# A change to a kernel

A Trainium2 kernel in raw Bass. Each change is traced through the code before it is run; then its result is given, and at the end why.

## The inputs

From the reference program:

~~~python
kernel_name = 'mk_gnn_preln_d4_gnn_r16_9cd523'
~~~

The reference program's inputs, by name, type and shape:

~~~text
x: float32 [625, 512]
src: int32 [20000]
dst: int32 [20000]
edge_weight: float32 [20000]
node_vec1: float32 [625, 1]
L0_gnn_W_conv: float32 [512, 128]
L0_gnn_b_conv: float32 [128]
L0_gnn_W_lin: float32 [128, 512]
L0_gnn_b_lin: float32 [512]
L1_gnn_W_l: float32 [512, 512]
L1_gnn_W_r: float32 [512, 512]
L1_gnn_b: float32 [512]
L2_gnn_f_w1: float32 [64, 16]
L2_gnn_f_b1: float32 [16]
L2_gnn_f_w2: float32 [16, 16]
L2_gnn_f_b2: float32 [16]
L2_gnn_s1_w: float32 [4, 16, 512]
L2_gnn_s1_b: float32 [4, 512]
L2_gnn_b1_w: float32 [4, 16, 512]
L2_gnn_b1_b: float32 [4, 512]
L2_gnn_wq: float32 [4, 512, 512]
L2_gnn_bq: float32 [4, 512]
L2_gnn_wk: float32 [4, 512, 512]
L2_gnn_bk: float32 [4, 512]
L2_gnn_wv: float32 [4, 512, 512]
L2_gnn_bv: float32 [4, 512]
L2_gnn_wo: float32 [4, 512, 512]
L2_gnn_bo: float32 [4, 512]
L2_gnn_s2_w: float32 [4, 16, 512]
L2_gnn_s2_b: float32 [4, 512]
L2_gnn_b2_w: float32 [4, 16, 512]
L2_gnn_b2_b: float32 [4, 512]
L2_gnn_m_w1: float32 [4, 512, 512]
L2_gnn_m_b1: float32 [4, 512]
L2_gnn_m_w2: float32 [4, 512, 512]
L2_gnn_m_b2: float32 [4, 512]
L3_gnn_W_f: float32 [512, 4, 64]
L3_gnn_att_src_f: float32 [4, 64]
L3_gnn_att_dst_f: float32 [4, 64]
L3_gnn_bias_f: float32 [256]
L3_gnn_W_b: float32 [512, 4, 64]
L3_gnn_att_src_b: float32 [4, 64]
L3_gnn_att_dst_b: float32 [4, 64]
L3_gnn_bias_b: float32 [256]
L3_gnn_W_fuse: float32 [512, 512]
L3_gnn_b_fuse: float32 [512]
L3_gnn_bn_gamma: float32 [512]
L3_gnn_bn_beta: float32 [512]
~~~

## The kernel

This version passes the check below. Parts that the changes do not touch are left out, as marked.

~~~python
from contextlib import ExitStack
import numpy as np
import concourse.bass as bass
from concourse import mybir
F32 = mybir.dt.float32
F32R = mybir.dt.float32r
BF16 = mybir.dt.bfloat16
F16 = mybir.dt.float16
I32 = mybir.dt.int32
ALU = mybir.AluOpType
ACT = mybir.ActivationFunctionType
AX = mybir.AxisListType
P = 128
N = 625
NT = (N + P - 1) // P
NP = NT * P
TAIL = N - (NT - 1) * P
HALF = NP // 2
D = 512
KT = D // P
E = 20000
GROUP = 512
CH = GROUP // P
NG = (E + GROUP - 1) // GROUP
ELAST = E - (NG - 1) * GROUP
WIN = 40
PASS_MUL = 2 ** 16 // WIN + 1
assert all((i * PASS_MUL) >> 16 == i // WIN for i in range(NP + 1))
HOT = 4
assert NG % HOT == 0 and NT * 2 * WIN <= 512
ACCW = NP + WIN
BLOCKS = 4
HEADS = 4
DH = D // HEADS
L3H = 4
L3C = D // (2 * L3H)
NJ = 2 * L3H
NF = 32
C16 = 16
EPS = 1e-5
NOEDGE = -1e30
RING = 6
STAGE = 2
LAG = 3
PRE_BIG = ["src", "w", "base", "dst"] + [f"l0_{t}" for t in range(NT)] + ["z1", "cond", "hall"]
MID_BIG = ["degw", "degc", "agg"] + [f"l1_{t}" for t in range(NT)]
def norm_order(ln):
    return [f"c{ln}_0", f"c{ln}_1", f"t{ln}_0", f"c{ln}_2", f"t{ln}_1", f"c{ln}_3", f"t{ln}_2",
            f"c{ln}_4", f"t{ln}_3", f"t{ln}_4"]
def attention_order(scores_first):
    steps = []
    for k in range(HEADS * NT + LAG):
        scores = [("S", k)] if k < HEADS * NT else []
        kk = k - LAG
        turned = [("PV", kk // NT - 1)] if kk >= NT and kk % NT == 0 else []
        turned += [("T", kk)] if kk >= 0 else []
        steps += scores + turned if scores_first else turned + scores
    return steps + [("PV", HEADS - 1)]
ATT = attention_order(True)
ATT_ACT = attention_order(False)
IN_HEADS = (4, 6, 8, 10)
BLOCK_BIG = (norm_order(0) + [f"q{h}" for h in range(HEADS)] + [f"k{h}" for h in range(HEADS)]
             + [f"v{t}" for t in range(NT)] + [f"{a}{b}" for a, b in ATT] + norm_order(1)
             + [f"m{o}" for o in range(KT)])
L3_BIG = ([f"l3_{t}" for t in range(NT)] + [f"mt{t}" for t in range(NT)] + ["as"]
          + [f"am{j}" for j in range(NJ)] + ["vt"]
          + ["vb0"] + sum([[f"vb{j + 1}", f"va{j}"] if j < NJ - 1 else [f"va{j}"] for j in range(NJ)], [])
          + ["rec"] + [f"rb{k}" for k in range(KT)] + [f"f{o}" for o in range(KT)])
PRE_ROW = ["vec", "brow"] + [f"o{t}" for t in range(NT)]
MID_ROW = [f"z{t}" for t in range(NT)] + sum([[f"r{t}", f"a{t}"] for t in range(NT)], [])
BLOCK_ROW = [f"wo{t}" for t in range(NT)] + [f"m2_{t}" for t in range(NT)]
L3_ROW = [f"H{t}" for t in range(NT)] + sum([[f"P{j}a", f"P{j}b"] for j in range(NJ)], []) + [f"y{t}" for t in range(NT)]
NBIG, NROW = 3, 2
ROW_SPLIT = (3 * P, NP - 3 * P)
NE = 4
assert PRE_BIG.index("hall") == len(PRE_BIG) - 1 and PRE_BIG.index("hall") % NBIG == 2
BIG0 = {n: i for i, n in enumerate(PRE_BIG + MID_BIG)}
BIGB = len(BIG0)
BIGBLK = {n: BIGB + i for i, n in enumerate(BLOCK_BIG)}
BIG3 = {n: BIGB + BLOCKS * len(BLOCK_BIG) + i for i, n in enumerate(L3_BIG)}
ROW0 = {n: i for i, n in enumerate(PRE_ROW + MID_ROW)}
ROWB = len(ROW0)
ROWBLK = {n: ROWB + i for i, n in enumerate(BLOCK_ROW)}
ROW3 = {n: ROWB + BLOCKS * len(BLOCK_ROW) + i for i, n in enumerate(L3_ROW)}
assert len(BLOCK_BIG) % NBIG == 0 and len(BLOCK_ROW) % NROW == 0
Q_CONV, Q_LIN, Q_L, Q_R = 0, 1, 2, 2 + KT
RING_BLK = 2 + 2 * KT
PERBLK = 6 * KT
F_LOADS = 3 + 2 * 4
VECS = 3 * BLOCKS * KT + 4 * KT + 1
RING_L3 = RING_BLK + BLOCKS * PERBLK
S_COND = RING_BLK
S_BLK = S_COND + 4
S_PERBLK = PERBLK + 4
S_L3 = S_BLK + BLOCKS * S_PERBLK
assert PERBLK % RING == 0 and S_PERBLK % STAGE == 0
WQ, WK, WV, WO, W1, W2 = (KT * i for i in range(6))
LN_L1, LN_IN, LN_BLK = NT, 2 * NT, 3 * NT
LN_L3 = LN_BLK + NT + BLOCKS * 2 * NT
XN_L3 = LN_BLK + BLOCKS * 2 * NT
def wide(ap640):
    return ap640.rearrange("p (h n) -> p h n", h=2)
def build(nc, a, out):
    ctx = ExitStack()
    with ctx:
        def sb(name, shape, dt):
            return ctx.enter_context(nc.sbuf_tensor(name, shape, dt))
        def sem(name):
            return ctx.enter_context(nc.semaphore(name))
# ... lines 110 to 120 left out
        bias = sb("bias", [P, 3, D], F32)
# ... lines 122 to 162 left out
        yT = arena3[:, 0:2 * KT * NP].rearrange("p (s k n) -> p s k n", s=2, k=KT)
# ... lines 164 to 167 left out
        vrow = arena2[:, :].rearrange("p (s k n) -> p s k n", s=2, k=NT)
# ... lines 169 to 181 left out
        vbuf = acc[:, 6 * NP + 2 * D:6 * NP + 4 * D].rearrange("p (b n) -> p b n", b=2)
# ... lines 183 to 198 left out
        psum = ctx.enter_context(nc.psum_tensor("psum", [P, 2 * NBIG + NROW, D], F32))
        big = [psum[:, 2 * i:2 * i + 2, :] for i in range(NBIG)]
        row = [psum[:, 2 * NBIG + i, :] for i in range(NROW)]
        den_col = psum[:, 2 * NBIG + 1, D - NT * NJ:D]
        def bwide(u):
            return big[u % NBIG][:, :, 0:HALF]
        def bflat(u):
            return big[u % NBIG][:, :, :].rearrange("p h n -> p (h n)")[:, 0:NP]
        def scat(b):
            return big[b // 2][:, b % 2, 0:NT * 2 * WIN]
        def brow(u):
            return row[u % NROW][:, :]
        big_full = sem("big_full")
        big_read = sem("big_read")
        row_full = sem("row_full")
        row_read = sem("row_read")
        raw_ld = [sem(f"raw_ld{i}") for i in range(STAGE)]
        split_done = sem("split_done")
# ... lines 217 to 224 left out
        bias_ld = sem("bias_ld")
# ... lines 226 to 251 left out
        st_up = sem("st_up")
# ... lines 253 to 262 left out
        xb_up = sem("xb_up")
# ... lines 264 to 271 left out
        vhi_up = sem("vhi_up")
        vlo_up = sem("vlo_up")
# ... lines 274 to 307 left out
        def ld_count(n):
            dmas = {S_COND + i: 5 for i in range(4)}
            for b in range(BLOCKS):
                dmas |= {S_BLK + b * S_PERBLK + PERBLK + i: 5 for i in range(4)}
            return sum(16 * dmas.get(i, 1) for i in range(n % STAGE, n + 1, STAGE))
        LD_PERBLK = ld_count(S_BLK + S_PERBLK) - ld_count(S_BLK)
        def ringpart(m):
            return ringw[:, m % RING, 0, :], ringw[:, m % RING, 1, :]
        def wait_apart(eng, semaphore, value):
            eng.wait_ge(semaphore, value)
            if not isinstance(value, int):
                eng.nop(nofuse=True)
        block = ctx.enter_context(nc.Block())
        def item_used(eng, n):
            j, st = divmod(n, NT)
            if st < NT - 1:
                eng.wait_ge(p_used, j * (NT - 1) + st + 1)
            else:
                eng.wait_ge(row_full, ROW3[f"P{j}b"] + 1)
        def pool_l3(g, rstd_of, rest):
            def item(i):
                rest(S_L3 + i, ringpart(RING_L3 + i))
# ... lines 330 to 353 left out
            def item(i):
                high(S_L3 + i, ringpart(RING_L3 + i)[0])
# ... lines 356 to 377 left out
            def rows_high(name, rows):
                act.wait_ge(big_full, BIG3[name] + 1)
                act.activation(l3rows[0:rows, 0, :], bflat(BIG3[name])[0:rows, :], ACT.Copy).then_inc(l3hi_up, 1)
            def sums(j):
                mine, other = (j % 2) * L3C, (1 - j % 2) * L3C
                act.wait_ge(row_full, ROW3[f"P{j}b"] + 1)
                if j >= 2:
                    act.wait_ge(den_full, j - 1)
                for h in range(2):
                    act.activation(den_row[h][other:other + 1], brow(ROW3[f"P{j}{'ab'[h]}"])[other:other + 1, 0:ROW_SPLIT[h]], ACT.Copy).then_inc(den_up, 1)
                for h in range(2):
                    act.activation(comb[mine:mine + L3C, j // 2, h * ROW_SPLIT[0]:h * ROW_SPLIT[0] + ROW_SPLIT[h]],
                                   brow(ROW3[f"P{j}{'ab'[h]}"])[mine:mine + L3C, 0:ROW_SPLIT[h]], ACT.Copy).then_inc(row_read, 1)
# ... lines 391 to 393 left out
            def comb_high(k):
                act.wait_ge(big_read, BIG3[f"rb{k}"] + 1)
                act.activation(combT[:, 0, k, :], comb[:, k, :], ACT.Identity, bias=l3col[:, 0, k:k + 1]).then_inc(comb_hi_up, 1)
# ... lines 397 to 419 left out
                    def weight(k):
                        return [r[:, (k % 2) * w:(k % 2 + 1) * w] for r in ringpart(RING_L3 + 2 * d + k // 2)]
# ... lines 422 to 437 left out
            def spread(u, i, n):
                free_big(pe, u)
                pick = l3pick[0:n, i:i + 1].broadcast_to([n, P])
                wide_mm(pe, u, [(pick, l3rows[0:n, part, :]) for part in range(2)]).then_inc(big_full, 1)
# ... lines 442 to 451 left out
            def den_turn(j):
                at = (1 - j % 2) * L3C
                pe.wait_ge(den_up, 2 * j + 2)
                pe.wait_ge(row_read, ROW3[f"P{j}b"] + 1)
                for t in range(NT):
                    h, c = (0, t * P) if t < 3 else (1, t * P - ROW_SPLIT[0])
                    ins = pe.matmul(den_col[:, t * NJ + j:t * NJ + j + 1], den_row[h][at:at + 1, c:c + P], ident[at:at + 1, at:at + 1],
                                    start=True, stop=True, skip_group_check=True)
                ins.then_inc(den_full, 1)
# ... lines 461 to 526 left out
            def rows_rest(name, rows, nth):
                u = BIG3[name]
                dve.wait_ge(big_read, u)
                dve.wait_ge(l3hi_up, nth)
                dve.tensor_tensor(l3rows[0:rows, 1, :], bflat(u)[0:rows, :], f32(l3rows[0:rows, 0, :]), ALU.subtract).then_inc(big_read, 1)
# ... lines 532 to 551 left out
            def comb_rest(k):
                dve.wait_ge(comb_hi_up, k + 1)
                dve.scalar_tensor_tensor(combT[:, 1, k, :], comb[:, k, :], l3col[:, 0, k:k + 1], f32(combT[:, 0, k, :]),
                                         ALU.add, ALU.subtract).then_inc(comb_lo_up, 1)
            def second_branch(j):
                u = BIG3[f"vb{j}"]
                dve.wait_ge(big_full, u + 1)
                if j >= 2:
                    dve.wait_ge(big_read, BIG3[f"va{j - 2}"] + 1)
                dve.tensor_copy(wide(vbrow[j % 2]), bwide(u)).then_inc(big_read, 1)
# ... lines 562 to 608 left out
        def finish(sp):
            for t in range(NT):
                sp.wait_ge(row_read, ROW3[f"y{t}"] + 1)
                rows = TAIL if t == NT - 1 else P
                sp.dma_start(out[t * P:t * P + rows, :], x[0:rows, t, :]).then_inc(stored, 16)
            sp.wait_ge(stored, 16 * NT)
        @block.sync
        def _(sp):
# ... lines 617 to 628 left out
            def stage(n, src, it=0):
                if n >= STAGE:
                    sp.wait_ge(split_done, n - STAGE + 1 + it * S_PERBLK)
                to = raw[:, n % STAGE, :]
                if len(src.shape) == 3:
                    to = to.rearrange("p (k c) -> p k c", k=src.shape[1])
                sp.dma_start(to, src).then_inc(raw_ld[n % STAGE], 16)
            def stage_cond(n, w, b, it=0):
                sp.wait_ge(split_done, n - STAGE + 1 + it * S_PERBLK)
                for i in range(4):
                    sp.dma_start(raw[32 * i:32 * i + C16, n % STAGE, :], w).then_inc(raw_ld[n % STAGE], 16)
                sp.dma_start(raw[C16:P:32, n % STAGE, :], b.unsqueeze(0).broadcast_to([4, D])).then_inc(raw_ld[n % STAGE], 16)
            def columns(w, h):
                return w[:, h * P:(h + 1) * P].rearrange("(k p) c -> p k c", p=P)
# ... lines 643 to 656 left out
            assert v0 == VECS
            sp.dma_start(bias[:, 0, :], a["L0_gnn_b_lin"].partition_broadcast(P)).then_inc(col_ld, 16)
            sp.dma_start(bias[:, 1, :], a["L1_gnn_b"].partition_broadcast(P)).then_inc(col_ld, 16)
            for k in range(KT):
                stage(Q_L + k, a["L1_gnn_W_l"][k * P:(k + 1) * P, :])
            for k in range(KT):
                stage(Q_R + k, a["L1_gnn_W_r"][k * P:(k + 1) * P, :])
            with sp.Fori(0, BLOCKS) as it:
                for i, (w, b) in enumerate(conds):
                    stage_cond(S_COND + i, w[it], b[it], it)
                for q in (WQ, WK, WV, WO, W1, W2):
                    for i in range(KT):
                        src = columns(by_col[q][it], i) if q in by_col else by_row[q][it][i * P:(i + 1) * P, :]
                        stage(S_BLK + q + i, src, it)
            for i, (w, b) in enumerate(conds):
                stage_cond(S_L3 - 4 + i, w[BLOCKS - 1], b[BLOCKS - 1])
            for i, w in enumerate((a["L3_gnn_W_f"], a["L3_gnn_W_b"])):
# ... lines 674 to 678 left out
        def pool_l2(g, rstd_of, rest, rest_cond):
# ... lines 680 to 687 left out
            with g.Fori(0, BLOCKS) as it:
                def rests(q, first, last):
                    for i in range(first, last):
                        rest(S_BLK + q + i, ringpart(RING_BLK + q + i), it)
                def add_bias(ln, t, b):
                    g.wait_ge(xn_up, LN_BLK + it * 2 * NT + ln * NT + t + 1)
                    g.tensor_tensor(z[:, t, :], z[:, t, :], bias[:, b, :], ALU.add).then_inc(xb_up, 1)
                rests(WQ, 2, KT)
                rests(WK, 0, 2)
                g.wait_ge(bias_ld, 48 * it + 48)
                for t in range(NT):
                    add_bias(0, t, 1)
                rests(WK, 2, KT)
                rests(WV, 0, KT)
                rests(WO, 0, 2)
                for t in range(NT):
                    g.wait_ge(vhi_up, it * NT + t + 1)
                    g.tensor_tensor(vrow[:, 1, t, :], vbuf[:, t % 2, :], vrow[:, 0, t, :].bitcast(F32), ALU.subtract).then_inc(vlo_up, 1)
                for k in range(HEADS * NT):
                    wait_apart(g, rden_up, it * HEADS * NT + k + 1)
                    g.tensor_scalar(pbuf[:, k % 4, :], pbuf[:, k % 4, :], rden[:, k:k + 1], flag[:, 1, k % NT:k % NT + 1],
                                    ALU.mult, ALU.mult).then_inc(pn_up, 1)
                    if k in IN_HEADS:
                        i = IN_HEADS.index(k)
                        rests(WO if i < 2 else W1, (i + 2) % KT, (i + 2) % KT + 1)
                for t in range(NT):
                    rstd_of(LN_BLK + it * 2 * NT + NT + t, t)
                rests(W1, 2, KT)
                for t in range(NT):
                    add_bias(1, t, 2)
                    if t in (1, 2):
# ... lines 719 to 729 left out
        def _(g):
            own = [0]
            def step(ins):
                own[0] += 1
                ins.then_inc(gstep, 1)
                g.wait_ge(gstep, own[0])
# ... lines 736 to 758 left out
            def rstd_of(i, slot):
                wait_apart(g, aggr_up, i + 1)
                g.tensor_scalar(veps[:, slot:slot + 1], mv[:, slot, 1:2], EPS, 1.0, ALU.add, ALU.mult).then_inc(eps_up, 1)
                g.wait_ge(eps_up, i + 1)
                g.tensor_tensor(rstd[:, slot:slot + 1], veps[:, slot:slot + 1], half[:, 0:1], ALU.pow).then_inc(rstd_up, 1)
            def rest(n, to, it=0):
                g.wait_ge(shi_up, n + 1 + it * S_PERBLK)
                g.tensor_tensor(to[1], raw[:, n % STAGE, :], to[0].bitcast(F32), ALU.subtract).then_inc(split_done, 1)
# ... lines 767 to 803 left out
            for t in range(NT):
                g.wait_ge(xn_up, t + 1)
                g.wait_ge(row_read, ROW0["brow"] + 1)
                g.tensor_tensor(x[:, t, :], x[:, t, :], bias[:, 0, :], ALU.add).then_inc(xb_up, 1)
            for m in range(4, RING + 1):
                rest(m, ringpart(m))
# ... lines 810 to 815 left out
        def act_l2(act, high):
            with act.Fori(0, BLOCKS) as it:
                nb, nr = it * len(BLOCK_BIG), it * len(BLOCK_ROW)
                def highs(q, first, last):
                    for i in range(first, last):
                        high(S_BLK + q + i, ringpart(RING_BLK + q + i)[0], it)
                def turned(ln, t):
                    u = BIGBLK[f"t{ln}_{t}"]
                    act.wait_ge(big_full, u + nb + 1)
                    act.activation(yT[:, 0, :, t * P:(t + 1) * P], bflat(u)[:, 0:D].rearrange("p (k n) -> p k n", k=KT),
                                   ACT.Copy).then_inc(yhi_up, 1)
                act.wait_ge(row_read, ROWB + nr)
                for i, b in enumerate(("bv", "bo", "m_b2")):
                    act.dma_start(bias[:, i, :], a["L2_gnn_" + b][it].partition_broadcast(P)).then_inc(bias_ld, 16)
                for t in range(NT):
                    if t < 4:
                        highs((WQ, WK)[t // 2], (t + 2) % KT, (t + 2) % KT + 1)
                    turned(0, t)
                for i, to in enumerate((qT, kT)):
                    for h in range(HEADS):
                        u = BIGBLK["qk"[i] + str(h)]
                        act.wait_ge(big_full, u + nb + 1)
                        act.activation(wide(to[:, 0, h, :]), bwide(u), ACT.Identity,
                                       bias=bqk[:, i, bass.ds(it * KT + h, 1)]).then_inc(qkhi_up, 1)
                        n = i * HEADS + h + 2
                        highs((WK, WV, WO)[n // KT], n % KT, n % KT + 1)
                for t in range(NT):
                    act.wait_ge(big_read, BIGBLK[f"v{t}"] + nb + 1)
                    act.activation(vrow[:, 0, t, :], vbuf[:, t % 2, :], ACT.Copy).then_inc(vhi_up, 1)
                for what, k in ATT_ACT:
                    if what == "S":
                        act.wait_ge(big_read, BIGBLK[f"S{k}"] + nb + 1)
                        act.activation(pbuf[:, k % 4, :], pbuf[:, k % 4, :], ACT.Exp, bias=nsmax[:, k:k + 1],
                                       scale=-1.0, accum_out=den[:, k:k + 1]).then_inc(exp_up, 1)
                        if k in IN_HEADS:
                            i = IN_HEADS.index(k)
                            highs(WO if i < 2 else W1, (i + 2) % KT, (i + 2) % KT + 1)
                    elif what == "T":
                        u = BIGBLK[f"T{k}"]
                        act.wait_ge(big_full, u + nb + 1)
                        act.activation(pT[:, 0, :, (k % NT) * P:(k % NT + 1) * P], bflat(u).rearrange("p (k n) -> p k n", k=NT),
                                       ACT.Copy).then_inc(phi_up, 1)
                    else:
                        u = BIGBLK[f"PV{k}"]
                        act.wait_ge(big_full, u + nb + 1)
                        act.activation(wide(qT[:, 0, k, :]), bwide(u), ACT.Copy).then_inc(ohi_up, 1)
                for t in range(NT):
                    turned(1, t)
                    if t == 2:
                        act.wait_ge(row_full, ROWBLK["wo4"] + nr + 1)
                    if t >= 2:
                        highs((W1, W1, W2)[t - 2], (2, 3, 0)[t - 2], (3, 4, 1)[t - 2])
                highs(W2, 1, 2)
                for o in range(KT):
                    act.wait_ge(big_read, BIGBLK[f"m{o}"] + nb + 1)
                    act.activation(kT[:, 0, o, :], rbuf[:, o % 2, :], ACT.Copy).then_inc(hhi_up, 1)
                    if o < 2:
                        highs(W2, 2 + o, 3 + o)
# ... lines 874 to 879 left out
        def _(act):
            def high(n, to, it=0):
                act.wait_ge(raw_ld[n % STAGE], ld_count(n) + it * LD_PERBLK)
                act.activation(to, raw[:, n % STAGE, :], ACT.Copy).then_inc(shi_up, 1)
            act.wait_ge(const1, 4)
            act.dma_start(tmp64[0][:, 0:N], a["node_vec1"].rearrange("n o -> o n").broadcast_to([2 * NF, N])).then_inc(f_ld, 16)
# ... lines 886 to 894 left out
            def turned_relu(u, i, t):
                act.wait_ge(big_full, u + 1)
                act.activation(yT[:, 0, :, t * P:(t + 1) * P], bflat(u)[:, 0:D].rearrange("p (k n) -> p k n", k=KT),
                               ACT.Relu).then_inc(yhi_up, 1)
# ... lines 899 to 951 left out
        def wide_mm(pe, u, terms):
            for i, (l, r) in enumerate(terms):
                for h in range(2):
                    ins = pe.matmul(big[u % NBIG][:, h, 0:HALF], l, r[:, h * HALF:(h + 1) * HALF],
                                    start=(i == 0), stop=(i == len(terms) - 1))
            return ins
        def row_mm(pe, to, terms):
            for i, (l, r) in enumerate(terms):
                ins = pe.matmul(to, l, r, start=(i == 0), stop=(i == len(terms) - 1))
            return ins
        def parts(l, r):
            return [(l[0], r[0]), (l[0], r[1]), (l[1], r[0])]
        def free_big(pe, u, it=0):
            if u >= NBIG:
                pe.wait_ge(big_read, u - NBIG + 1 + it)
        def free_row(pe, u, it=0):
            if u >= NROW:
                pe.wait_ge(row_read, u - NROW + 1 + it)
        def turn(pe, u, src, n):
            for k in range(n):
                ins = pe.transpose(bflat(u)[:, k * P:(k + 1) * P], src[:, k * P:(k + 1) * P], ident[:, :])
            return ins
        def wcol(m, k):
            return [w[:, k * P:(k + 1) * P] for w in ringpart(m)]
        def tile_of(t2, k, t):
            return [t2[:, s, k, t * P:(t + 1) * P] for s in range(2)]
        def both(t2, k):
            return [t2[:, s, k, :] for s in range(2)]
        def pe_l2(pe):
            pe.wait_ge(condT_up, 2)
            with pe.Fori(0, BLOCKS) as it:
                nb, nr, ns = it * len(BLOCK_BIG), it * len(BLOCK_ROW), it * S_PERBLK
                def cond(ln, t):
                    u = BIGBLK[f"c{ln}_{t}"]
                    free_big(pe, u, nb)
                    if t == 0:
                        pe.wait_ge(split_done, S_COND + 2 * ln + 2 + ns)
                    for i in range(2):
                        ins = pe.matmul(big[u % NBIG][:, i, :], condT[:, t * P:(t + 1) * P], condw[:, 2 * ln + i, :], start=True, stop=True)
                    ins.then_inc(big_full, 1)
                def turn_y(ln, t):
                    u = BIGBLK[f"t{ln}_{t}"]
                    free_big(pe, u, nb)
                    pe.wait_ge(big_read, BIGBLK[f"c{ln}_{t}"] + nb + 1)
                    turn(pe, u, ybuf[:, t % 2, :], KT).then_inc(big_full, 1)
                for n in norm_order(0):
                    (cond if n[0] == "c" else turn_y)(0, int(n[3]))
                pe.wait_ge(big_read, BIGBLK["t0_4"] + nb + 1)
                for i in range(2):
                    for h in range(HEADS):
                        u = BIGBLK["qk"[i] + str(h)]
                        free_big(pe, u, nb)
                        q = (WQ, WK)[i] + h
                        pe.wait_ge(split_done, S_BLK + q + 1 + ns)
                        wide_mm(pe, u, sum([parts(wcol(RING_BLK + q, k), both(yT, k)) for k in range(KT)], [])).then_inc(big_full, 1)
                pe.wait_ge(split_done, S_BLK + WV + KT + ns)
                for t in range(NT):
                    u = BIGBLK[f"v{t}"]
                    free_big(pe, u, nb)
                    row_mm(pe, big[u % NBIG][:, 0, :], sum([parts(tile_of(yT, k, t), ringpart(RING_BLK + WV + k)) for k in range(KT)], [])).then_inc(big_full, 1)
                for what, k in ATT:
                    u = BIGBLK[f"{what}{k}"]
                    free_big(pe, u, nb)
                    if what == "S":
                        h, t = k // NT, k % NT
                        pe.wait_ge(big_read, BIGBLK[f"k{h}"] + nb + 1)
                        wide_mm(pe, u, parts(tile_of(qT, h, t), both(kT, h))).then_inc(big_full, 1)
                    elif what == "T":
                        pe.wait_ge(pn_up, it * HEADS * NT + k + 1)
                        turn(pe, u, pbuf[:, k % 4, :], NT).then_inc(big_full, 1)
                    else:
                        pe.wait_ge(big_read, BIGBLK[f"T{k * NT + NT - 1}"] + nb + 1)
                        pe.wait_ge(vlo_up, (it + 1) * NT)
                        wide_mm(pe, u, sum([parts([vrow[:, s, st, k * DH:(k + 1) * DH] for s in range(2)], both(pT, st))
                                            for st in range(NT)], [])).then_inc(big_full, 1)
                pe.wait_ge(big_read, BIGBLK["PV3"] + nb + 1)
                pe.wait_ge(split_done, S_BLK + WO + KT + ns)
                def out_row(t):
                    u = ROWBLK[f"wo{t}"]
                    free_row(pe, u, nr)
                    row_mm(pe, brow(u)[:, :], sum([parts(tile_of(qT, h, t), ringpart(RING_BLK + WO + h)) for h in range(HEADS)], [])).then_inc(row_full, 1)
                out_row(0)
                rows = 1
                for n in norm_order(1):
# ... lines 1036 to 1038 left out
                    (cond if n[0] == "c" else turn_y)(1, int(n[3]))
                pe.wait_ge(big_read, BIGBLK["t1_4"] + nb + 1)
                for o in range(KT):
                    u = BIGBLK[f"m{o}"]
                    free_big(pe, u, nb)
                    pe.wait_ge(split_done, S_BLK + W1 + o + 1 + ns)
                    wide_mm(pe, u, sum([parts(wcol(RING_BLK + W1 + o, k), both(yT, k)) for k in range(KT)], [])).then_inc(big_full, 1)
                pe.wait_ge(hlo_up, (it + 1) * KT)
                pe.wait_ge(split_done, S_BLK + W2 + KT + ns)
                for t in range(NT):
                    u = ROWBLK[f"m2_{t}"]
                    free_row(pe, u, nr)
                    row_mm(pe, brow(u)[:, :], sum([parts(tile_of(kT, k, t), ringpart(RING_BLK + W2 + k)) for k in range(KT)], [])).then_inc(row_full, 1)
        @block.tensor
        def _(pe):
# ... lines 1054 to 1068 left out
            def turn_norm(u, i, t):
                free_big(pe, u)
                pe.wait_ge(xn_up, i + 1)
                turn(pe, u, xn[:, t % 2, :], KT).then_inc(big_full, 1)
# ... lines 1073 to 1075 left out
            pe.wait_ge(vec_ld, 16 * 9)
            pe.transpose(brow(u)[:, 0:VECS], vec[:, :], ident[0:VECS, 0:VECS]).then_inc(row_full, 1)
            u = BIG0["z1"]
            free_big(pe, u)
# ... lines 1080 to 1159 left out
        def dve_l2(dve, tile_stats, normalise, f32):
            dve.wait_ge(mask_up, NT)
            for t in range(NT):
# ... lines 1163 to 1165 left out
                dve.wait_ge(xn_up, LN_IN + t + 1)
                dve.tensor_scalar(z[:, t, :], xn[:, t % 2, :], 0.0, None, ALU.max).then_inc(z_up, 1)
                dve.wait_ge(z_up, t + 1)
                tile_stats(LN_BLK + t, NT + t, z[:, t, :])
            with dve.Fori(0, BLOCKS) as it:
                nb, nr = it * len(BLOCK_BIG), it * len(BLOCK_ROW)
                def scaled(ln, t):
                    i = LN_BLK + it * 2 * NT + ln * NT + t
                    normalise(i, i, (NT + ln * NT + t) % (2 * NT), z[:, t, :], t)
                    u = BIGBLK[f"c{ln}_{t}"]
                    dve.wait_ge(big_full, u + nb + 1)
                    dve.wait_ge(xn_up, i + 1)
                    if t >= 2:
                        dve.wait_ge(big_full, BIGBLK[f"t{ln}_{t - 2}"] + nb + 1)
                    dve.scalar_tensor_tensor(ybuf[:, t % 2, :], big[u % NBIG][:, 0, :], 1.0, xn[:, t % 2, :],
                                             ALU.add, ALU.mult).then_inc(y1_up, 1)
                    dve.wait_ge(y1_up, it * 2 * NT + ln * NT + t + 1)
                    dve.tensor_tensor(ybuf[:, t % 2, :], big[u % NBIG][:, 1, :], ybuf[:, t % 2, :], ALU.add).then_inc(big_read, 1)
                def turned_rest(ln, t):
                    u = BIGBLK[f"t{ln}_{t}"]
                    dve.wait_ge(yhi_up, 2 * NT + it * 2 * NT + ln * NT + t + 1)
                    dve.tensor_tensor(yT[:, 1, :, t * P:(t + 1) * P], bflat(u)[:, 0:D].rearrange("p (k n) -> p k n", k=KT),
                                      f32(yT[:, 0, :, t * P:(t + 1) * P]), ALU.subtract).then_inc(big_read, 1)
                def residual(name, t, xb, i, slot):
                    u = ROWBLK[f"{name}{t}"]
                    dve.wait_ge(row_full, u + nr + 1)
                    dve.wait_ge(xb_up, xb)
                    dve.tensor_tensor(z[:, t, :], brow(u)[:, :], z[:, t, :], ALU.add).then_inc(row_read, 1)
                    dve.wait_ge(row_read, u + nr + 1)
                    tile_stats(i, slot, z[:, t, :])
                for n in norm_order(0):
                    (scaled if n[0] == "c" else turned_rest)(0, int(n[3]))
                for i, to in enumerate((qT, kT)):
                    for h in range(HEADS):
                        u = BIGBLK["qk"[i] + str(h)]
                        dve.wait_ge(qkhi_up, it * 2 * HEADS + i * HEADS + h + 1)
                        dve.scalar_tensor_tensor(wide(to[:, 1, h, :]), bwide(u), bqk[:, i, bass.ds(it * KT + h, 1)],
                                                 wide(f32(to[:, 0, h, :])), ALU.add, ALU.subtract).then_inc(big_read, 1)
                for t in range(NT):
                    u = BIGBLK[f"v{t}"]
                    dve.wait_ge(bias_ld, 48 * it + 48)
                    dve.wait_ge(big_full, u + nb + 1)
                    if t >= 2:
                        dve.wait_ge(vlo_up, it * NT + t - 1)
                    dve.tensor_tensor(vbuf[:, t % 2, :], big[u % NBIG][:, 0, :], bias[:, 0, :], ALU.add).then_inc(big_read, 1)
                heads = it * HEADS * NT
                for what, k in ATT + [("last", 0)]:
                    if what == "S":
                        u = BIGBLK[f"S{k}"]
                        t = k % NT
                        if k >= 4:
                            dve.wait_ge(big_full, BIGBLK[f"T{k - 4}"] + nb + 1)
                        wait_apart(dve, big_full, u + nb + 1)
                        dve.tensor_tensor_reduce(wide(pbuf[:, k % 4, :]), bwide(u), wide(mask[:, t, :]), -DH ** -0.5, 3e38,
                                                 ALU.add, ALU.min, nsmax[:, k:k + 1]).then_inc(big_read, 1)
# ... lines 1221 to 1240 left out
                for o in range(KT + 1):
                    if o < KT:
                        u = BIGBLK[f"m{o}"]
                        dve.wait_ge(big_full, u + nb + 1)
                        if o >= 2:
                            dve.wait_ge(hlo_up, it * KT + o - 1)
                        dve.tensor_scalar(wide(rbuf[:, o % 2, :]), bwide(u), bqk[:, 2, bass.ds(it * KT + o, 1)], 0.0,
                                          ALU.add, ALU.max).then_inc(big_read, 1)
                    if o >= 1:
                        dve.wait_ge(hhi_up, it * KT + o)
                        dve.tensor_tensor(kT[:, 1, o - 1, :], rbuf[:, (o - 1) % 2, :], f32(kT[:, 0, o - 1, :]), ALU.subtract).then_inc(hlo_up, 1)
                for t in range(NT):
                    residual("m2_", t, xb + NT + t, LN_BLK + (it + 1) * 2 * NT + t, NT + t)
            for t in range(NT):
                dve.tensor_tensor(x[:, t, :], x[:, t, :], z[:, t, :], ALU.add).then_inc(x_up, 1)
        @block.vector
        def _(dve):
            own = [0]
            def step(ins):
                own[0] += 1
                ins.then_inc(dstep, 1)
                dve.wait_ge(dstep, own[0])
            def f32(ap):
                return ap.bitcast(F32)
# ... lines 1265 to 1281 left out
            step(dve.tensor_copy(base_f[:, :], bflat(u)[:, 0:NG]))
            dve.tensor_reduce(span[:, 0:1], bflat(u)[:, NG:2 * NG], AX.X, ALU.max).then_inc(big_read, 1)
            u = BIG0["dst"]
            dve.wait_ge(big_full, u + 1)
# ... lines 1286 to 1299 left out
            def tile_stats(i, slot, src):
                dve.bn_stats(stats[:, slot, :], src).then_inc(st_up, 1)
                wait_apart(dve, st_up, i + 1)
                dve.bn_aggr(mv[:, slot, :], stats[:, slot, :]).then_inc(aggr_up, 1)
            def normalise(i, ixn, slot, src, t):
                dve.wait_ge(rstd_up, i + 1)
                dve.tensor_scalar(xn[:, t % 2, :], src, mv[:, slot, 0:1], rstd[:, slot:slot + 1],
                                  ALU.subtract, ALU.mult).then_inc(xn_up, 1)
            def turned_rest(u, i, t):
                dve.wait_ge(yhi_up, i + 1)
                dve.scalar_tensor_tensor(yT[:, 1, :, t * P:(t + 1) * P], bflat(u)[:, 0:D].rearrange("p (k n) -> p k n", k=KT),
                                         0.0, f32(yT[:, 0, :, t * P:(t + 1) * P]), ALU.max, ALU.subtract).then_inc(big_read, 1)
            def relu_norm(first, slot0, names, yfirst):
                for t in range(NT + 1):
                    if t < NT:
                        if t >= 2:
                            dve.wait_ge(big_full, names[t - 2] + 1)
                        normalise(first + t, first + t, slot0 + t, x[:, t, :], t)
                    if t >= 1:
                        turned_rest(names[t - 1], yfirst + t - 1, t - 1)
# ... lines 1320 to 1327 left out
            MAGIC = 1.5 * 2.0 ** 23
            step(dve.tensor_scalar(kf, ph, float(1 / (2 * np.pi)), MAGIC, ALU.mult, ALU.add))
            step(dve.tensor_scalar(kf, kf, MAGIC, None, ALU.subtract))
            TURN_HI = 6.28125
# ... lines 1332 to 1366 left out
                def hot(g, b):
                    dve.wait_ge(scat_full, kp * NG + g + 1)
                    for j in range(CH - 1):
                        ins = dve.tensor_scalar(hot_src[b][:, j, :], iota16[:, :], src_col[:, j, bass.ds(g, 1)], None, ALU.is_equal)
                    ins.then_inc(hot_src_up, 1)
                    dve.tensor_tensor(hot_dst[:, b, :, 0:WIN], iota16[:, 0:WIN].unsqueeze(1).broadcast_to([P, CH, WIN]),
                                      dst_rel[:, :, bass.ds(g, 1)].broadcast_to([P, CH, WIN]), ALU.is_equal).then_inc(hot_dst_up, 1)
                def add(g, b):
                    w0 = dve.value_load(base_i[0:1, bass.ds(g, 1)], min_val=0, max_val=NP)
                    dve.wait_ge(scat_full, kp * NG + g + HOT + 1)
                    dve.wait_ge(scat_read, kp * NG + g + HOT)
                    win = adjacc[:, :, :, bass.ds(w0, WIN)]
                    dve.tensor_tensor(win, scat(b).rearrange("p (t c n) -> p t c n", t=NT, c=2), win, ALU.add).then_inc(scat_read, 1)
# ... lines 1380 to 1397 left out
            def own_sums(name, to):
                u = BIG0[name]
                dve.wait_ge(big_full, u + 1)
                for t in range(NT):
                    ins = dve.tensor_tensor_reduce(xn[:, t // KT, (t % KT) * P:(t % KT + 1) * P], bflat(u)[:, t * P:(t + 1) * P],
                                                   ident[:, :], 1.0, 0.0, ALU.mult, ALU.add, to[:, t:t + 1])
                ins.then_inc(big_read, 1)
                dve.wait_ge(big_read, u + 1)
# ... lines 1406 to 1466 left out
NAMES = (
# ... lines 1468 to 1475 left out
def kernel(**inputs):
# ... lines 1477 to 1482 left out
    for name in NAMES:
        v = np.ascontiguousarray(inputs[name])
        arrays["in_" + name] = v
        aps[name] = nc.dram_tensor("in_" + name, v.shape, mybir.dt.from_np(v.dtype), kind="ExternalInput").ap()
    out = nc.dram_tensor("out_x", (N, D), F32, kind="ExternalOutput").ap()
# ... lines 1488 to 1491 left out
~~~

## The check

Each version is built for the chip and then run in the instruction-level simulator with its race detector on. The run must end, and the outputs must be finite and agree with the reference within bounds. A version can fail by a data race, a semaphore race, a deadlock, NaN or inf, wrong values, a read of memory that it has not written, or a refusal by the build. The simulator fills memory that was never written with NaN and refuses most reads of bytes that still belong to an earlier tile.

## Change 1, to the kernel above

~~~diff
--- before.py
+++ after.py
@@ -47,6 +47,11 @@
 def norm_order(ln):
     return [f"c{ln}_0", f"c{ln}_1", f"t{ln}_0", f"c{ln}_2", f"t{ln}_1", f"c{ln}_3", f"t{ln}_2",
             f"c{ln}_4", f"t{ln}_3", f"t{ln}_4"]
+def values_among(norm, at):
+    steps = []
+    for n in norm:
+        steps += [f"v{t}" for t in range(NT) if at[t] == n] + [n]
+    return steps + [f"v{t}" for t in range(NT) if at[t] is None]
 def attention_order(scores_first):
     steps = []
     for k in range(HEADS * NT + LAG):
@@ -58,22 +63,25 @@
     return steps + [("PV", HEADS - 1)]
 ATT = attention_order(True)
 ATT_ACT = attention_order(False)
-IN_HEADS = (4, 6, 8, 10)
+V_MADE = ("c0_3", "c0_4", "t0_4", None, None)
+V_READ = ("t0_3", "t0_4", None, None, None)
 BLOCK_BIG = (norm_order(0) + [f"q{h}" for h in range(HEADS)] + [f"k{h}" for h in range(HEADS)]
-             + [f"v{t}" for t in range(NT)] + [f"{a}{b}" for a, b in ATT] + norm_order(1)
-             + [f"m{o}" for o in range(KT)])
+             + [f"{a}{b}" for a, b in ATT] + norm_order(1) + [f"m{o}" for o in range(KT)])
 L3_BIG = ([f"l3_{t}" for t in range(NT)] + [f"mt{t}" for t in range(NT)] + ["as"]
           + [f"am{j}" for j in range(NJ)] + ["vt"]
           + ["vb0"] + sum([[f"vb{j + 1}", f"va{j}"] if j < NJ - 1 else [f"va{j}"] for j in range(NJ)], [])
           + ["rec"] + [f"rb{k}" for k in range(KT)] + [f"f{o}" for o in range(KT)])
 PRE_ROW = ["vec", "brow"] + [f"o{t}" for t in range(NT)]
 MID_ROW = [f"z{t}" for t in range(NT)] + sum([[f"r{t}", f"a{t}"] for t in range(NT)], [])
-BLOCK_ROW = [f"wo{t}" for t in range(NT)] + [f"m2_{t}" for t in range(NT)]
+BLOCK_ROW = [f"v{t}" for t in range(NT)] + [f"wo{t}" for t in range(NT)] + [f"m2_{t}" for t in range(NT)]
 L3_ROW = [f"H{t}" for t in range(NT)] + sum([[f"P{j}a", f"P{j}b"] for j in range(NJ)], []) + [f"y{t}" for t in range(NT)]
 NBIG, NROW = 3, 2
 ROW_SPLIT = (3 * P, NP - 3 * P)
 NE = 4
 assert PRE_BIG.index("hall") == len(PRE_BIG) - 1 and PRE_BIG.index("hall") % NBIG == 2
+BIG_SPARE, ROW_SPARE = -len(BLOCK_BIG) % NBIG, -len(BLOCK_ROW) % NROW
+BLOCK_BIG += [f"spare{i}" for i in range(BIG_SPARE)]
+BLOCK_ROW += [f"spare{i}" for i in range(ROW_SPARE)]
 BIG0 = {n: i for i, n in enumerate(PRE_BIG + MID_BIG)}
 BIGB = len(BIG0)
 BIGBLK = {n: BIGB + i for i, n in enumerate(BLOCK_BIG)}
@@ -82,7 +90,6 @@
 ROWB = len(ROW0)
 ROWBLK = {n: ROWB + i for i, n in enumerate(BLOCK_ROW)}
 ROW3 = {n: ROWB + BLOCKS * len(BLOCK_ROW) + i for i, n in enumerate(L3_ROW)}
-assert len(BLOCK_BIG) % NBIG == 0 and len(BLOCK_ROW) % NROW == 0
 Q_CONV, Q_LIN, Q_L, Q_R = 0, 1, 2, 2 + KT
 RING_BLK = 2 + 2 * KT
 PERBLK = 6 * KT
@@ -94,7 +101,7 @@
 S_PERBLK = PERBLK + 4
 S_L3 = S_BLK + BLOCKS * S_PERBLK
 assert PERBLK % RING == 0 and S_PERBLK % STAGE == 0
-WQ, WK, WV, WO, W1, W2 = (KT * i for i in range(6))
+WV, WQ, WK, WO, W1, W2 = (KT * i for i in range(6))
 LN_L1, LN_IN, LN_BLK = NT, 2 * NT, 3 * NT
 LN_L3 = LN_BLK + NT + BLOCKS * 2 * NT
 XN_L3 = LN_BLK + BLOCKS * 2 * NT
@@ -664,7 +671,7 @@
             with sp.Fori(0, BLOCKS) as it:
                 for i, (w, b) in enumerate(conds):
                     stage_cond(S_COND + i, w[it], b[it], it)
-                for q in (WQ, WK, WV, WO, W1, W2):
+                for q in (WV, WQ, WK, WO, W1, W2):
                     for i in range(KT):
                         src = columns(by_col[q][it], i) if q in by_col else by_row[q][it][i * P:(i + 1) * P, :]
                         stage(S_BLK + q + i, src, it)
@@ -692,24 +699,22 @@
                 def add_bias(ln, t, b):
                     g.wait_ge(xn_up, LN_BLK + it * 2 * NT + ln * NT + t + 1)
                     g.tensor_tensor(z[:, t, :], z[:, t, :], bias[:, b, :], ALU.add).then_inc(xb_up, 1)
-                rests(WQ, 2, KT)
-                rests(WK, 0, 2)
+                rests(WV, 2, KT)
+                rests(WQ, 0, 2)
                 g.wait_ge(bias_ld, 48 * it + 48)
                 for t in range(NT):
                     add_bias(0, t, 1)
-                rests(WK, 2, KT)
-                rests(WV, 0, KT)
-                rests(WO, 0, 2)
                 for t in range(NT):
                     g.wait_ge(vhi_up, it * NT + t + 1)
                     g.tensor_tensor(vrow[:, 1, t, :], vbuf[:, t % 2, :], vrow[:, 0, t, :].bitcast(F32), ALU.subtract).then_inc(vlo_up, 1)
+                rests(WQ, 2, KT)
+                rests(WK, 0, KT)
+                rests(WO, 0, KT)
+                rests(W1, 0, 2)
                 for k in range(HEADS * NT):
                     wait_apart(g, rden_up, it * HEADS * NT + k + 1)
                     g.tensor_scalar(pbuf[:, k % 4, :], pbuf[:, k % 4, :], rden[:, k:k + 1], flag[:, 1, k % NT:k % NT + 1],
                                     ALU.mult, ALU.mult).then_inc(pn_up, 1)
-                    if k in IN_HEADS:
-                        i = IN_HEADS.index(k)
-                        rests(WO if i < 2 else W1, (i + 2) % KT, (i + 2) % KT + 1)
                 for t in range(NT):
                     rstd_of(LN_BLK + it * 2 * NT + NT + t, t)
                 rests(W1, 2, KT)
@@ -827,10 +832,17 @@
                 act.wait_ge(row_read, ROWB + nr)
                 for i, b in enumerate(("bv", "bo", "m_b2")):
                     act.dma_start(bias[:, i, :], a["L2_gnn_" + b][it].partition_broadcast(P)).then_inc(bias_ld, 16)
-                for t in range(NT):
+                for n in values_among([f"t0_{t}" for t in range(NT)], V_READ):
+                    t = int(n[-1])
+                    if n[0] == "v":
+                        act.wait_ge(row_read, ROWBLK[n] + nr + 1)
+                        act.activation(vrow[:, 0, t, :], vbuf[:, t % 2, :], ACT.Copy).then_inc(vhi_up, 1)
+                        continue
                     if t < 4:
-                        highs((WQ, WK)[t // 2], (t + 2) % KT, (t + 2) % KT + 1)
+                        highs((WV, WQ)[t // 2], (t + 2) % KT, (t + 2) % KT + 1)
                     turned(0, t)
+                highs(WQ, 2, KT)
+                highs(WK, 0, 2)
                 for i, to in enumerate((qT, kT)):
                     for h in range(HEADS):
                         u = BIGBLK["qk"[i] + str(h)]
@@ -838,18 +850,12 @@
                         act.activation(wide(to[:, 0, h, :]), bwide(u), ACT.Identity,
                                        bias=bqk[:, i, bass.ds(it * KT + h, 1)]).then_inc(qkhi_up, 1)
                         n = i * HEADS + h + 2
-                        highs((WK, WV, WO)[n // KT], n % KT, n % KT + 1)
-                for t in range(NT):
-                    act.wait_ge(big_read, BIGBLK[f"v{t}"] + nb + 1)
-                    act.activation(vrow[:, 0, t, :], vbuf[:, t % 2, :], ACT.Copy).then_inc(vhi_up, 1)
+                        highs((WK, WO, W1)[n // KT], n % KT, n % KT + 1)
                 for what, k in ATT_ACT:
                     if what == "S":
                         act.wait_ge(big_read, BIGBLK[f"S{k}"] + nb + 1)
                         act.activation(pbuf[:, k % 4, :], pbuf[:, k % 4, :], ACT.Exp, bias=nsmax[:, k:k + 1],
                                        scale=-1.0, accum_out=den[:, k:k + 1]).then_inc(exp_up, 1)
-                        if k in IN_HEADS:
-                            i = IN_HEADS.index(k)
-                            highs(WO if i < 2 else W1, (i + 2) % KT, (i + 2) % KT + 1)
                     elif what == "T":
                         u = BIGBLK[f"T{k}"]
                         act.wait_ge(big_full, u + nb + 1)
@@ -994,9 +1000,19 @@
                     free_big(pe, u, nb)
                     pe.wait_ge(big_read, BIGBLK[f"c{ln}_{t}"] + nb + 1)
                     turn(pe, u, ybuf[:, t % 2, :], KT).then_inc(big_full, 1)
-                for n in norm_order(0):
-                    (cond if n[0] == "c" else turn_y)(0, int(n[3]))
-                pe.wait_ge(big_read, BIGBLK["t0_4"] + nb + 1)
+                def values(t):
+                    u = ROWBLK[f"v{t}"]
+                    free_row(pe, u, nr)
+                    pe.wait_ge(big_read, BIGBLK[f"t0_{t}"] + nb + 1)
+                    if t == 0:
+                        pe.wait_ge(split_done, S_BLK + WV + KT + ns)
+                    row_mm(pe, brow(u)[:, :], sum([parts(tile_of(yT, k, t), ringpart(RING_BLK + WV + k)) for k in range(KT)], [])).then_inc(
+                        row_full, 1 + ROW_SPARE * (t == NT - 1))
+                for n in values_among(norm_order(0), V_MADE):
+                    if n[0] == "v":
+                        values(int(n[1]))
+                    else:
+                        (cond if n[0] == "c" else turn_y)(0, int(n[3]))
                 for i in range(2):
                     for h in range(HEADS):
                         u = BIGBLK["qk"[i] + str(h)]
@@ -1004,11 +1020,6 @@
                         q = (WQ, WK)[i] + h
                         pe.wait_ge(split_done, S_BLK + q + 1 + ns)
                         wide_mm(pe, u, sum([parts(wcol(RING_BLK + q, k), both(yT, k)) for k in range(KT)], [])).then_inc(big_full, 1)
-                pe.wait_ge(split_done, S_BLK + WV + KT + ns)
-                for t in range(NT):
-                    u = BIGBLK[f"v{t}"]
-                    free_big(pe, u, nb)
-                    row_mm(pe, big[u % NBIG][:, 0, :], sum([parts(tile_of(yT, k, t), ringpart(RING_BLK + WV + k)) for k in range(KT)], [])).then_inc(big_full, 1)
                 for what, k in ATT:
                     u = BIGBLK[f"{what}{k}"]
                     free_big(pe, u, nb)
@@ -1042,7 +1053,8 @@
                     u = BIGBLK[f"m{o}"]
                     free_big(pe, u, nb)
                     pe.wait_ge(split_done, S_BLK + W1 + o + 1 + ns)
-                    wide_mm(pe, u, sum([parts(wcol(RING_BLK + W1 + o, k), both(yT, k)) for k in range(KT)], [])).then_inc(big_full, 1)
+                    wide_mm(pe, u, sum([parts(wcol(RING_BLK + W1 + o, k), both(yT, k)) for k in range(KT)], [])).then_inc(
+                        big_full, 1 + BIG_SPARE * (o == KT - 1))
                 pe.wait_ge(hlo_up, (it + 1) * KT)
                 pe.wait_ge(split_done, S_BLK + W2 + KT + ns)
                 for t in range(NT):
@@ -1193,21 +1205,25 @@
                     dve.tensor_tensor(z[:, t, :], brow(u)[:, :], z[:, t, :], ALU.add).then_inc(row_read, 1)
                     dve.wait_ge(row_read, u + nr + 1)
                     tile_stats(i, slot, z[:, t, :])
-                for n in norm_order(0):
-                    (scaled if n[0] == "c" else turned_rest)(0, int(n[3]))
+                def values(t):
+                    u = ROWBLK[f"v{t}"]
+                    dve.wait_ge(bias_ld, 48 * it + 48)
+                    dve.wait_ge(row_full, u + nr + 1)
+                    if t >= 2:
+                        dve.wait_ge(vlo_up, it * NT + t - 1)
+                    dve.tensor_tensor(vbuf[:, t % 2, :], brow(u), bias[:, 0, :], ALU.add).then_inc(
+                        row_read, 1 + ROW_SPARE * (t == NT - 1))
+                for n in values_among(norm_order(0), V_READ):
+                    if n[0] == "v":
+                        values(int(n[1]))
+                    else:
+                        (scaled if n[0] == "c" else turned_rest)(0, int(n[3]))
                 for i, to in enumerate((qT, kT)):
                     for h in range(HEADS):
                         u = BIGBLK["qk"[i] + str(h)]
                         dve.wait_ge(qkhi_up, it * 2 * HEADS + i * HEADS + h + 1)
                         dve.scalar_tensor_tensor(wide(to[:, 1, h, :]), bwide(u), bqk[:, i, bass.ds(it * KT + h, 1)],
                                                  wide(f32(to[:, 0, h, :])), ALU.add, ALU.subtract).then_inc(big_read, 1)
-                for t in range(NT):
-                    u = BIGBLK[f"v{t}"]
-                    dve.wait_ge(bias_ld, 48 * it + 48)
-                    dve.wait_ge(big_full, u + nb + 1)
-                    if t >= 2:
-                        dve.wait_ge(vlo_up, it * NT + t - 1)
-                    dve.tensor_tensor(vbuf[:, t % 2, :], big[u % NBIG][:, 0, :], bias[:, 0, :], ALU.add).then_inc(big_read, 1)
                 heads = it * HEADS * NT
                 for what, k in ATT + [("last", 0)]:
                     if what == "S":
@@ -1245,7 +1261,7 @@
                         if o >= 2:
                             dve.wait_ge(hlo_up, it * KT + o - 1)
                         dve.tensor_scalar(wide(rbuf[:, o % 2, :]), bwide(u), bqk[:, 2, bass.ds(it * KT + o, 1)], 0.0,
-                                          ALU.add, ALU.max).then_inc(big_read, 1)
+                                          ALU.add, ALU.max).then_inc(big_read, 1 + BIG_SPARE * (o == KT - 1))
                     if o >= 1:
                         dve.wait_ge(hhi_up, it * KT + o)
                         dve.tensor_tensor(kT[:, 1, o - 1, :], rbuf[:, (o - 1) % 2, :], f32(kT[:, 0, o - 1, :]), ALU.subtract).then_inc(hlo_up, 1)
~~~

### Trace

1. Hunks in order.
- `values_among`, `V_MADE`, `V_READ`: place v0..v4 among norm steps for the PE, DVE and ACT; `IN_HEADS` removed.
- `BLOCK_BIG` loses v0..v4; `BLOCK_ROW` gains them in front. Spare names are appended at the end of both; the divisibility assert goes.
- Weight order becomes WV, WQ, WK, WO, W1, W2, in the constants and in the SP loop.
- Pool: rests reordered, vlo moved forward, rests in heads removed.
- ACT: vhi moved into the turn loop, highs reordered.
- PE: `values(t)` writes `brow(u)`; the wait on t0_4 before q0 is removed; m3 increments `big_full` by 1 + `BIG_SPARE`; v4 increments `row_full` by 1 + `ROW_SPARE`.
- DVE: `values(t)` reads `brow(u)`, and v4 increments `row_read` by 1 + `ROW_SPARE`; m3 increments `big_read` by 1 + `BIG_SPARE`.

2. Big counts. `ATT` has 20 S + 20 T + 4 PV = 44. The old block was 10+8+5+44+10+4 = 81. The new one is 76, so `BIG_SPARE` = 2 and the length is 78. The spares are entries 76 and 77, directly after m3 at 75. PE m3 brings `big_full` from base+75 to base+78, and DVE m3 does the same to `big_read`. The next block's c0_0 is entry 78. No named step lies between m3 and the spares, so each count matches its name.

3. Is yT complete before q0, now that the t0_4 wait is gone? norm_order(0) takes entries 0..9, with t0_4 at 9 and q0 at 10. `free_big` for q0 asks only for base+8, which covers c0_4 at 7. The PE runs v3 and v4 after t0_4, however, and `values(4)` does `pe.wait_ge(big_read, BIGBLK[f"t0_{t}"] + nb + 1)`, which is base+10. The PE issues q0 after that wait, so yT is ready.

4. Ring slots, RING = 6, relative m. WV is 0..3, WQ 4..7, WK 8..11, WO 12..15, W1 16..19.
- ACT writes WQ2 (m=6, slot of WV0) after its v4 step, whose `act.wait_ge(row_read, ROWBLK[n] + nr + 1)` follows DVE's v4 read and thus PE's v4 matmuls.
- WK2 (m=10) replaces WQ0 after `big_full` q0, and q0 alone used that column group.
- After q2, WO0 (12) replaces WQ2 (6). After k0, WO2 (14) replaces WK0 (8). After k3, W1_1 (17) replaces WK3 (11).
These are ordered. How ACT makes WV 0 and 1 lies in lines left out.

5. Could the moved steps block each other? DVE order is ..., c0_4, v0, t0_3, v1, t0_4, v2, v3, v4. PE order is ..., c0_2, t0_1, v0, c0_3, t0_2, v1, c0_4, t0_3, v2, t0_4, v3, v4.
- PE v0 needs WV3 split: Pool does `rests(WV, 2, KT)` first, and ACT makes those highs at t=0,1.
- PE v2 needs row_read of v0, which DVE reaches after c0_4 and t0_2, both already issued by the PE.
- DVE v2 needs vlo of v0; Pool gets there after five `add_bias` calls, whose xn_up DVE has already given.
- The last Pool rests (WK, WO, W1 0..1) match highs that ACT issues from q0 to k3, before any exp. No cycle appears.

6. Row counts. v0..v4 are entries 0..4, wo0..wo4 are 5..9, m2_0..m2_4 are 10..14. That is 15, so `ROW_SPARE` = 1 and spare0 is entry 15, at the very end. Where is the extra increment made? In `row_full, 1 + ROW_SPARE * (t == NT - 1)` of PE `values`, at v4, entry 4. The m2 matmuls keep `.then_inc(row_full, 1)`.
Running block 0 with base ROWB: after v0..v3 the count is 4, after v4 it is 6. The name order wants 5.

7. Who waits for 6? `residual("wo", 0, ...)` has `dve.wait_ge(row_full, u + nr + 1)` with u = ROWB+5, so base+6. That is met by v4, long before wo0. Does something else order DVE behind PE's wo0? `xb_up` comes from Pool's `add_bias(0, t, 1)`, made near the block's start. The PE starts wo0 only after `pe.wait_ge(big_read, BIGBLK["PV3"] + nb + 1)`. That increment is DVE's on PV3. After it DVE is free to read `brow(u)`, while the PE still has 12 matmuls of wo0 to issue into the same bank. The call sites of `residual` for wo are left out, but its printed waits are the ones meant to order this read, and neither covers wo0. So DVE reads row bank (ROWB+5)%2 while the PE writes it: unordered accesses, which the Trainium skill also gives as a PSUM collision for TensorE write against VectorE read in one bank.

8. Does the shift persist? wo1 waits base+7, met by wo0's increment; wo4 waits base+10, met by wo3. m2_4 waits base+15 while m2_3 brings 6+5+4 = 15. Every wo and m2 read is one step early. Only at the end does the total of 16 agree with the block length.

9. row_read has the same shift. DVE v4 takes it to base+6.
- `free_row` for wo2 (entry 7) asks base+6, meant as wo0 read, and v4 already satisfies it. The PE may overwrite wo0's bank unread.
- In `residual`, `dve.wait_ge(row_read, u + nr + 1)` for wo0 is base+6, already met, so `tile_stats` issues `bn_stats` on z[:, 0] with no wait on the add that wrote it. The Trainium skill states that a same-engine read-after-write on VectorE is unsafe without a semaphore.
- ACT's `act.wait_ge(row_full, ROWBLK["wo4"] + nr + 1)`, ahead of the high of W1_2 (m=18, slot of WO0 at 12), is met by wo3.

10. Remaining places. The new operands are legal: `tensor_tensor` has one PSUM input and writes SBUF, and a [128, 512] F32 row fits a 2 KiB bank. `vbuf` lies in `acc` and `vrow` in `arena2`; whether ybuf or others share those bytes is in left-out lines and is not needed here. Each semaphore concerned has one incrementing engine for these steps, so the fault is a read or overwrite before its producer or consumer finishes, and not two engines filling one count.

11. Weighing. Counts run ahead, so nothing blocks. The off-by-one on `row_full` and `row_read` from v4 onward holds on every schedule, and is first met at wo0 in block 0, where wrong values could also follow. The race detector should report the unordered row-bank or z access first. Forecast: data race.

Verdict before the run: it fails with a data race (chance of passing: 3 in 100).

### Result

The version failed with a data race.

~~~text
RaceCondition: Single-core race (core 0)
READ(z) without proper synchronization with prior op WRITE(z) which is DVE instruction #523, but this READ is only synchronized with DVE instructions through #521.
Prior Instruction I-6049 : DVE TensorTensor wait:S[xb_up]>=R[DVE_tmp_6046] out=[dt.float32@z_set:[[2560, 128], [1, 512]]] in=[dt.float32@psum_set+3584:[[4096, 128], [1, 512]], dt.float32@z_set:[[2560, 128], [1, 512]]] op=AluOpType.add  update:S[row_read]++1
Current Instruction I-6051 : DVE BNStats wait:S[row_read]>=R[DVE_tmp_6043] out=[dt.float32@stats_set:[[60, 128], [1, 6]]] in=[dt.float32@z_set:[[2560, 128], [1, 512]]]  update:S[st_up]++1
~~~

## Trying a fix

Steps 6 and 9 found it: v4's doubled `row_read` increment meets wo0's wait early, so BNStats reads `z` before I-6049 (#523) is known complete. Names must match counts. Placing the spare right after v4 corrects both `row_full` and `row_read`, including `free_row` and ACT's wo4 wait.

~~~diff
--- before.py
+++ after.py
@@ -82,5 +82,5 @@
 BIG_SPARE, ROW_SPARE = -len(BLOCK_BIG) % NBIG, -len(BLOCK_ROW) % NROW
 BLOCK_BIG += [f"spare{i}" for i in range(BIG_SPARE)]
-BLOCK_ROW += [f"spare{i}" for i in range(ROW_SPARE)]
+BLOCK_ROW[NT:NT] = [f"spare{i}" for i in range(ROW_SPARE)]
 BIG0 = {n: i for i, n in enumerate(PRE_BIG + MID_BIG)}
 BIGB = len(BIG0)
~~~

The spare becomes entry 5, wo0..wo4 become 6..10 and m2_0..m2_4 become 11..15. After v4 both counts are base+6, so wo0 needs base+7, its own increment. The block length stays 16. The wo and m2 rows change banks; `free_row` for wo0 and wo1 still waits for v4's read. The remaining risk is a hidden second fault, such as shared bytes of `vbuf` or `vrow` in left-out lines. Chance of passing: 87 in 100.

The patched version passed the check.

The run confirms that the race on z is gone and that the renumbered rows pass; the patched version was not run on a chip. The patch cures the fault: each printed row wait now asks for its own step's count. It gives up nothing the change set out to do. The code shows another place: one increment at v4, and the extra one in PE's m2_4 matmul and in `residual` for m2_4.

## Why change 1 failed

A count in a numbered semaphore sequence means what its name says only if the extra increment for a padding entry is made after the step directly before that entry has been counted, or together with it, and no later than the count of the step directly after it. This rule comes from the code. Before the change the rows had ten entries and no padding, each step added 1, and an assert required an even length.

A chip could be harmed too: the Trainium skill's VectorE page says a same-engine read-after-write without a semaphore can read stale data, and its PSUM page makes a TensorE write against a VectorE read of one bank a collision, which the early `row_full` permits (not run).

The trace in hindsight. Step 6 decided it, by setting the double increment at entry 4 against a spare at entry 15; step 9 then named the very pair reported. The counts of steps 2, 4, 8 and 9 hold when recomputed.

Step 5 is false in one detail: "match highs that ACT issues from q0 to k3". `highs(WK, 0, 2)` stands before the q loop; only WK2 onward comes in it. The absence of a cycle is unaffected.

Step 7 rested partly on the unprinted call sites of `residual`. The message confirms the z race, not the row-bank race (not run). By the printed counts the patched version does not have the row-bank race: wo0 waits for base+7, and wo4 is entry 10, waits base+11 and gets 6+5 = 11.

To carry over. When padding entries are added to a numbered semaphore sequence, check that the extra increment is made at the padding's place in the list, for instance by the step directly before it; a matching total per block hides every wait in between that is one early.
